# A change to a kernel

A Trainium2 kernel in raw Bass for eight cores. Each change is traced through the code before it is run; then its result is given, and at the end why.

## The inputs

From the reference program:

~~~python
kernel_name = 'mk_hybrid_d1_jaxref_1024_564f90'
~~~

The reference program's inputs, by name, type and shape, before any split over the cores:

~~~text
L0_attn_a_x: float32 [8, 4096, 1024]
L0_attn_a_Wq: float32 [2048, 1024]
L0_attn_a_Wkv_down: float32 [64, 1024]
L0_attn_a_Wk_up: float32 [2048, 64]
L0_attn_a_Wv_up: float32 [2048, 64]
L0_attn_a_Wo: float32 [1024, 2048]
L0_attn_b_q_w: float32 [1024, 1024]
L0_attn_b_q_b: float32 [1024]
L0_attn_b_k_w: float32 [1024, 1024]
L0_attn_b_k_b: float32 [1024]
L0_attn_b_v_w: float32 [1024, 1024]
L0_attn_b_v_b: float32 [1024]
L0_attn_b_out_w: float32 [1024, 1024]
L0_attn_b_out_b: float32 [1024]
L0_attn_b_proj: float32 [256, 64]
L0_attn_b_gamma: float32 [1024]
L0_attn_b_beta: float32 [1024]
L0_ffn_router_indices: int32 [2048, 2]
L0_ffn_routing_weights: float32 [2048, 8]
L0_ffn_gate_up_proj: float32 [8, 1024, 2048]
L0_ffn_gate_up_proj_bias: float32 [8, 2048]
L0_ffn_down_proj: float32 [8, 1024, 1024]
L0_ffn_down_proj_bias: float32 [8, 1024]
~~~

## The kernel

This version passes the check below. Parts that the changes do not touch are left out, as marked.

~~~python
import numpy as np
from contextlib import ExitStack
import concourse.bass as bass
import concourse.mybir as mybir
from concourse.bass_utils import run_bass_kernel_spmd
F32 = mybir.dt.float32
F16 = mybir.dt.float16
I32 = mybir.dt.int32
AX = mybir.AxisListType.X
AF = mybir.ActivationFunctionType
OP = mybir.AluOpType
NCORES = 8
T = 4096
D = 1024
NT = T // 128
# ... lines 16 to 18 left out
LN_EPS = 1e-5
# ... lines 20 to 22 left out
def build_routing(router_indices, routing_weights):
# ... lines 24 to 39 left out
    GT = len(rows) // 128
# ... lines 41 to 44 left out
    return dict(GT=GT, groups=groups, idx=np.ascontiguousarray(np.concatenate([gidx, didx], axis=1)),
                wtok=np.ascontiguousarray(wtok))
def build_program(rt):
    nc = bass.Bass("TRN2", target_bir_lowering=False)
    GT, groups = rt["GT"], rt["groups"]
# ... lines 50 to 70 left out
    dsc = lambda n, sh, dt=F32: nc.dram_tensor(n, sh, dt, kind="Internal").ap()
    xres = dsc("xres", [T, D])
# ... lines 73 to 78 left out
    with es:
        A1 = es.enter_context(nc.sbuf_tensor("A1", [128, 32768], F16))
        A2 = es.enter_context(nc.sbuf_tensor("A2", [128, 24576], F16))
        A3 = es.enter_context(nc.sbuf_tensor("A3", [128, 40960], F16))
        id_sb = es.enter_context(nc.sbuf_tensor("id_sb", [128, 128], F16))
        tri_sb = es.enter_context(nc.sbuf_tensor("tri_sb", [128, 128], F16))
        A4 = es.enter_context(nc.sbuf_tensor("A4", [128, 6656], F16))
# ... lines 86 to 91 left out
        wtk = es.enter_context(nc.sbuf_tensor("wtk", [128, 32], F32))
        st_a = es.enter_context(nc.sbuf_tensor("st_a", [128, 2 * 4 * 12], F32))
# ... lines 94 to 100 left out
        def v1(ar, c0, cols):
            return ar.ap()[:, c0:c0 + cols]
        def vf(ar, c0, cols_f32):
            return ar.ap().bitcast(F32)[:, c0 // 2:c0 // 2 + cols_f32]
# ... lines 105 to 112 left out
        xb_n = [v1(A2, 18432 + i * 1024, 1024) for i in range(4)] + \
               [v1(A3, 36864 + i * 1024, 1024) for i in range(4)]
        xt_n = [vf(A3, i * 2048, 1024) for i in range(8)]
        wq_stage = [v1(A3, 16384 + i * 1024, 1024) for i in range(16)]
        wo_stage = [v1(A3, i * 2048, 2048) for i in range(8)]
        woT = [v1(A3, 16384 + i * 1024, 1024) for i in range(8)]
        xr_n = [vf(A1, i * 2048, 1024) for i in range(4)]
        qab = [[v1(A4, 2560 + i * 2048 + j * 512, 512) for j in range(4)] for i in range(2)]
# ... lines 121 to 128 stand in the diff
        stf = [vf(A1, 24704 + j * 520, 260) for j in range(8)]
        st16b = [v1(A1, 28864 + j * 260, 260) for j in range(8)]
        st16r = [v1(A1, 30944 + i * 260, 260) for i in range(2)]
        att = [v1(A1, 31984, 512), v1(A4, 2048, 512)]
        MVB = vf(A1, 32496, 64)
        RSB = vf(A1, 32624, 32)
# ... lines 135 to 140 stand in the diff
        vwB = [v1(A2, c * 1024, 1024) for c in range(8)]
        owB = [v1(A2, 8192 + c * 1024, 1024) for c in range(8)]
        gmrf = vf(A2, 16384, 1024)
        btrf = vf(A2, 18432, 1024)
        obrf = vf(A2, 20480, 1024)
        atmB = v1(A2, 22528, 1024)
# ... lines 147 to 154 left out
        xiB = [vf(A3, 32768 + i * 2048, 1024) for i in range(2)]
        xoB = [vf(A3, 36864, 1024), vf(A3, 38912, 1024), xiB[1]]
        xnB = [v1(A4, i * 1024, 1024) for i in range(2)]
        RB = [vf(A4, 2560 + i * 2048, 1024) for i in range(2)]
        vbx = v1(A4, 4608, 1024)
        W1S = [v1(A1, 0, 16384), v1(A3, 16384, 16384)]
        W2S = [v1(A2, 8192 + i * 8192, 8192) for i in range(2)]
        b2S = [vf(A2, 4096 + i * 2048, 1024) for i in range(2)]
        xgS = [v1(A2, i * 1024, 1024) for i in range(4)] + [v1(A4, i * 1024, 1024) for i in range(2)]
# ... lines 164 to 170 stand in the diff
        uS = [vf(A1, 27264 + i * 1280, 640) for i in range(2)]
        sS = [vf(A1, 29824 + i * 1280, 640) for i in range(2)]
        sems = {}
        def S(name):
            if name not in sems:
                sems[name] = es.enter_context(nc.semaphore(name))
            return sems[name]
        pstage = vf(A1, 32256, 256)
# ... lines 179 to 185 stand in the diff
        NPAIR = A_HEADS // 2
        NIT = NPAIR * 8
# ... lines 188 to 190 left out
        FILL = []
        for _it in range(NIT + 1):
# ... lines 193 to 199 left out
            if 4 <= _it < NIT:
                _f += [("o", _it - 4, _h) for _h in range(2)]
            if _it == NIT:
                _f += [("o", _i, _h) for _i in range(NT - 4, NT) for _h in range(2)]
            FILL.append(_f)
        FG = [x for f in FILL for x in f]
# ... lines 206 to 214 stand in the diff
        NSLOT = 64
        NCH = NSLOT + 8
        TAIL = NSLOT - 8
        def has_x(s):
            return s % 2 == 0 and (s + 10) // 2 < NT
# ... lines 220 to 226 stand in the diff
                BF += [("at", _s)]
                BG += [("t", _s)]
            if _s + 2 < NSLOT:
                BG += [("q", _s + 2)]
            if 1 <= _s <= NSLOT:
                BG += [("a", _s - 1)]
# ... lines 233 to 238 left out
            if has_x(_s):
                BG += [("x", (_s + 10) // 2)]
            if _s + 1 < NSLOT:
                BF += [("f", 6 * (_s + 1) + _i) for _i in range(6)]
        BG_AT = {u: n for n, u in enumerate(BG)}
        BF_AT = {u: n for n, u in enumerate(BF)}
# ... lines 245 to 252 stand in the diff
            v.tensor_scalar(tt.bitcast(I32), vv.bitcast(I32), 1, None, OP.arith_shift_right).then_inc(S(sem), 1)
            v.wait_ge(S(sem), m + 1)
            v.tensor_scalar(yy.bitcast(I32), tt.bitcast(I32), -1, RSQRT_SEED, OP.mult, OP.add
                            ).then_inc(S(sem), 1)
            v.wait_ge(S(sem), m + 2)
            for r in range(3):
                v.tensor_tensor(tt, yy, yy, OP.mult).then_inc(S(sem), 1)
                v.wait_ge(S(sem), m + 3 * r + 3)
                v.scalar_tensor_tensor(tt, tt, -0.5, vv, OP.mult, OP.mult).then_inc(S(sem), 1)
                v.wait_ge(S(sem), m + 3 * r + 4)
                if r < 2:
                    v.scalar_tensor_tensor(yy, tt, 1.5, yy, OP.add, OP.mult).then_inc(S(sem), 1)
                    v.wait_ge(S(sem), m + 3 * r + 5)
        def dve_ln_rows(v, n, src, dst):
# ... lines 267 to 270 left out
            v.bn_aggr(mvR, bnR).then_inc(S("r_ag"), 1)
            v.wait_ge(S("r_ag"), n + 1)
            v.tensor_scalar(vvB, mvR[:, 1:2], LN_EPS, None, OP.add).then_inc(S("r_vv"), 1)
            v.wait_ge(S("r_vv"), n + 1)
            dve_rsqrt(v, "r_nr", 10 * n, vvB, yyB, ttB)
            v.scalar_tensor_tensor(rsR, ttB, 1.5, yyB, OP.add, OP.mult).then_inc(S("r_rs"), 1)
            v.wait_ge(S("r_rs"), n + 1)
            v.tensor_scalar(dst, src, mvR[:, 0:1], rsR, OP.subtract, OP.mult).then_inc(S("r_xn"), 1)
# ... lines 279 to 292 left out
        def gp_rows_ready(g, p):
# ... lines 294 to 297 left out
            if p == 1:
                g.wait_ge(S("b_v"), 2 * NT)
        def gp_rows_in(g, p, u0, u1):
            for u in range(u0, min(u1, GT)):
                if u >= NX:
                    g.wait_ge(S("f_tr"), p * GT + u - NX + 1)
                g.indirect_dma_start(xgS[u % NX], None, xnd, bass.IndirectOffsetOnAxis(idxT.ap()[:, u:u + 1], 0)
                                     ).then_inc(S(f"d_gx{u % NX}"), 16)
        def gp_rows_out(g, p):
            g.wait_ge(S("f_up"), (p + 1) * NJ)
            for q in range(4):
                g.wait_ge(S(f"d_ds{q}"), 16 * (p + 1) * n_of(q, 4, GT))
            for q in range(32):
                if q >= 8:
                    g.wait_ge(S("f_cb"), p * 16 + (q - 8) // 2 + 1)
                g.indirect_dma_start(dgS[q % 8], None, Dd,
                                     bass.IndirectOffsetOnAxis(idxT.ap()[:, GT + q:GT + q + 1], 0)
                                     ).then_inc(S(f"d_dg{q % 8}"), 16)
        def gp_program(g):
# ... lines 317 to 323 left out
            g.wait_ge(S("xb"), NT)
# ... lines 325 to 328 left out
            for e in range(N_EXP):
                if e >= 2:
                    g.wait_ge(S(f"d_cast{e % 2}"), 96 * (e // 2))
                for dst, src, parts in ((W1c, W1p, 4), (W2c, W2, 2)):
                    rows = D // parts
                    for q in range(parts):
                        if n > 0:
                            g.wait_ge(S("pv2"), 7 * n)
# ... lines 337 to 339 left out
            for i, w in enumerate((qw, kw, vw, ow)):
                for q in range(2):
                    g.wait_ge(S("pv2"), 7 * n)
# ... lines 343 to 348 left out
            def root(vv, c0, c1, n):
                yy, tt = yyP[:, c0:c1], ttP[:, c0:c1]
# ... lines 351 to 353 left out
                for r in range(3):
                    g.tensor_tensor(tt, yy, yy, OP.mult).then_inc(S("p_nr"), 1)
                    g.wait_ge(S("p_nr"), 12 * n + 4 * r + 2)
                    g.tensor_tensor(tt, tt, vv, OP.mult).then_inc(S("p_nr"), 1)
                    g.wait_ge(S("p_nr"), 12 * n + 4 * r + 3)
                    g.tensor_scalar(tt, tt, -0.5, 1.5, OP.mult, OP.add).then_inc(S("p_nr"), 1)
                    g.wait_ge(S("p_nr"), 12 * n + 4 * r + 4)
                    if r < 2:
                        g.tensor_tensor(yy, yy, tt, OP.mult).then_inc(S("p_nr"), 1)
                        g.wait_ge(S("p_nr"), 12 * n + 4 * r + 5)
# ... lines 364 to 370 stand in the diff
                                ).then_inc(S("b_pa"), 1)
                g.wait_ge(S("b_pa"), i + 1)
                g.tensor_tensor(r, r, obrf, OP.add).then_inc(S("b_pb"), 1)
                g.tensor_tensor(x, x, btrf, OP.add).then_inc(S("b_pr"), 1)
            g.wait_ge(S("b_obf"), 2)
            n, nv = 0, 0
            for s in range(1, NCH + 1):
# ... lines 378 to 380 left out
                if s % 2 == 1:
# ... lines 382 to 388 left out
                    for i in lanes:
                        if i == 0:
                            g.wait_ge(S("b_agi"), xin + 1)
                            g.tensor_scalar(vvP[:, 0:1], MVB[:, 2 * xin + 1:2 * xin + 2], LN_EPS, None, OP.add
                                            ).then_inc(S("p_vv"), 1)
                        else:
                            g.wait_ge(S("b_ago"), xout + 1)
                            g.tensor_scalar(vvP[:, 1:2], mvO[:, 1:2], LN2_EPS, None, OP.add).then_inc(S("p_vv"), 1)
# ... lines 397 to 400 left out
                    if xin is not None:
                        g.tensor_tensor(RSB[:, xin:xin + 1], yyP[:, 0:1], ttP[:, 0:1], OP.mult).then_inc(S("b_rs"), 1)
                    if xout is not None:
                        if xout > 0:
                            g.wait_ge(S("b_fin"), xout)
                        g.tensor_tensor(rsO, yyP[:, 1:2], ttP[:, 1:2], OP.mult).then_inc(S("b_ro"), 1)
                elif s >= 10 and (s - 10) // 2 < 16:
# ... lines 408 to 414 stand in the diff
                    root(vvP[:, 0:1], 0, 1, n)
                    n += 1
                    g.wait_ge(S("r_xn"), 16 + k)
                    g.tensor_tensor(rsR, yyP[:, 0:1], ttP[:, 0:1], OP.mult).then_inc(S("r_rs"), 1)
            gp_rows_in(g, 1, NX, GT)
            gp_rows_out(g, 1)
        def sp_w1(s, p, g, q):
            sl, e = (g + 1) % 2, groups[g][0]
            s.wait_ge(S(f"d_cast{e % 2}"), 96 * (e // 2 + 1))
            if g >= 2:
                s.wait_ge(S("f_up"), p * NJ + 8 * (g - 1))
            s.dma_start(out=W1S[sl].rearrange("p (k w) -> p k w", k=8)[:, 2 * q:2 * q + 2, :],
                        in_=W1c.rearrange("(a p) w -> a p w", p=128)[
                            groups[g][0] * 8 + 2 * q:groups[g][0] * 8 + 2 * q + 2, :, :].transpose([1, 0, 2])
                        ).then_inc(S(f"d_w1{sl}"), 16)
# ... lines 430 to 446 left out
        def sp_bw_in(s):
# ... lines 448 to 451 left out
            s.wait_ge(S("f_tr"), GT)
# ... lines 453 to 461 left out
        def sp_xc(s, p, i):
            if i >= 8:
                s.wait_ge(S(f"d_cs{i % 8}"), 16 * (p * 2 + 1))
            s.dma_start(out=xcS[i % 8], in_=xres[i * 128:(i + 1) * 128, :]).then_inc(S(f"d_xc{i % 8}"), 16)
        def sp_ffn(s, p):
            for g, (e, tile0, tiles, n, base) in enumerate(groups):
                if g + 2 < NGRP:
                    for q in range(4):
                        sp_w1(s, p, g + 2, q)
                elif g + 1 == NGRP:
# ... lines 472 to 478 stand in the diff
                    s.wait_ge(S("f_dev"), p * ND + 2 * u + 2)
                    s.dma_start(out=Dd[base + tt * 128:base + tt * 128 + m, :], in_=dsS[u % 4][0:m, :]).then_inc(S(f"d_ds{u % 4}"), 16)
                if g + 2 < NGRP:
                    sp_w2(s, p, g + 2)
# ... lines 483 to 505 stand in the diff
                             (wtk.ap()[:, :], wtok_in)):
                s.dma_start(out=dst, in_=src).then_inc(S("d_const"), 16)
            s.dma_start(out=pstage, in_=proj4).then_inc(S("d_const"), 16)
            for i in range(NT):
# ... lines 510 to 513 left out
            for i in range(NT + 3):
                if i < NT:
                    if i >= 4:
# ... lines 517 to 533 stand in the diff
                    s.wait_ge(S("fil_ev"), FG_AT[("o", k, 1)] + 1)
                    s.dma_start(out=xres[k * 128:(k + 1) * 128, :], in_=xr_n[k % 4]).then_inc(S(f"d_st{k % 4}"), 16)
                    if k < 16:
                        s.wait_ge(S("r_xn"), k + 1)
                        s.dma_start(out=xnd[k * 128:(k + 1) * 128, :], in_=xnB[k % 2]).then_inc(S(f"d_xn{k % 2}"), 16)
# ... lines 539 to 542 left out
            if NGRP > 1:
                for q in range(2):
                    sp_w1(s, 0, 1, q)
                sp_w2(s, 0, 1)
            sp_ffn(s, 0)
            def xo_in(i):
                if i >= 3:
# ... lines 550 to 560 stand in the diff
                if sl % 2 == 0:
                    i, k = (sl + 12) // 2, (sl - 10) // 2
                    if i < NT:
                        sp_xi(s, i)
# ... lines 565 to 568 left out
                elif sl >= 11:
                    k = (sl - 11) // 2
                    if k < 16:
                        s.wait_ge(S("r_xn"), 16 + k + 1)
                        s.dma_start(out=xnd[k * 128:(k + 1) * 128, :], in_=xnB[1]).then_inc(S(f"d_xn{k % 2}"), 16)
# ... lines 574 to 586 left out
                if sl == NSLOT + 3:
                    s.wait_ge(S("b_v"), 2 * NT)
                    for g in range(min(2, NGRP)):
                        sp_b2(s, 1, g)
                if sl == NCH - 1:
                    s.wait_ge(S("b_o"), 2 * NT)
# ... lines 593 to 595 left out
            for q in range(3):
                s.wait_ge(S(f"d_bst{q}"), 16 * n_of(q, 3, NT))
# ... lines 598 to 619 left out
        def b_pair(t, use):
            n = BF_AT[use]
            if n >= 2:
                kind, i = BF[n - 2]
                if kind == "at":
                    t.wait_ge(S("b_atm"), i + 1)
                else:
                    t.wait_ge(S("b_exp"), i + 1)
            return scp[n % 2].ap()
        def pe_b_x(t, i):
# ... lines 630 to 636 stand in the diff
            t.wait_ge(S("b_xev"), i + 1)
            bank = b_bank(t, ("v", n))
            xt = XTB[(i // 4) % 2]
# ... lines 640 to 740 left out
        def pe_b_tr(t, s):
            t.wait_ge(S("b_att"), 2 * s + 2)
            bank = b_bank(t, ("a", s)).bitcast(F16)
            for c in range(4):
                tr = t.transpose(bank[:, c * 128:(c + 1) * 128], att[s % 2][:, c * 128:(c + 1) * 128], id_sb.ap())
            tr.then_inc(S("b_tr"), 1)
# ... lines 747 to 756 left out
        def pe_ffn_rows_in(t, p, g):
            for u in range(groups[g][1], groups[g][1] + groups[g][2]):
                t.wait_ge(S(f"d_gx{u % NX}"), 16 * (p * n_of(u % NX, NX, GT) + u // NX + 1))
                if p * GT + u >= 2:
                    t.wait_ge(S("f_tev"), p * GT + u - 1)
                bank = pv[2 + u % 2].ap().bitcast(F16)
                for c in range(8):
                    tr = t.transpose(bank[:, c * 128:(c + 1) * 128], xgS[u % NX][:, c * 128:(c + 1) * 128],
                                     id_sb.ap())
                tr.then_inc(S("f_tr"), 1)
        def pe_ffn(t, p):
            for g, (e, tile0, tiles, n, base) in enumerate(groups):
                sl, w = (g + 1) % 2, (n + 1) // 2
                t.wait_ge(S(f"d_w1{sl}"), 64 * (p * n_of((sl + 1) % 2, 2, NGRP) + g // 2 + 1))
                t.wait_ge(S("f_tev"), p * GT + tile0 + tiles)
# ... lines 772 to 787 left out
                t.wait_ge(S(f"d_w2{g % 2}"), 16 * (p * n_of(g % 2, 2, NGRP) + g // 2 + 1))
                t.wait_ge(S("f_i"), p * NJ + 8 * (g + 1))
                if p == 1 and g == 0:
                    t.wait_ge(S("b_res"), 2 * NT)
# ... lines 792 to 802 left out
        def pe_b(t):
            t.wait_ge(S("d_bv"), 32)
            for i in range(4):
# ... lines 806 to 812 stand in the diff
                    pe_b_qk(t, s, w)
            t.wait_ge(S("d_bow"), 16)
            t.wait_ge(S("b_vbx"), 1)
            for half in range(2):
                bank = b_bank(t, ("b", half))
                for kc in range(8):
                    mm = t.matmul(bank, vbx[:, kc * 128:(kc + 1) * 128], owB[kc][:, half * 512:(half + 1) * 512],
                                  start=(kc == 0), stop=(kc == 7))
# ... lines 821 to 828 stand in the diff
                    pe_b_ato(t, s)
                if proj:
# ... lines 831 to 861 left out
        def pe_program(t):
# ... lines 863 to 866 left out
            for c in range(8):
                tr = t.transpose(bank[:, c * 64:(c + 1) * 64], kvst[0:64, c * 128:(c + 1) * 128],
                                 id_sb.ap()[0:64, 0:64])
            tr.then_inc(S("ptn"), 1)
            u += 1
            def rows_in(g, u):
                for q in range(4):
                    t.wait_ge(S("xb"), g * 4 + q + 1)
                    bank = ptn_fill(t, u)
                    for c in range(8):
                        tr = t.transpose(bank[:, c * 128:(c + 1) * 128],
                                         xb_n[(g * 4 + q) % 8][:, c * 128:(c + 1) * 128], id_sb.ap())
                    tr.then_inc(S("ptn"), 1)
# ... lines 880 to 888 left out
            def latent_rows(g, u):
                t.wait_ge(S("pre_a"), g + 1 + (8 if g > 3 else 0) + NPAIR * min(max(g - 4, 0), 2))
                bank = ptn_fill(t, u)
                for q in range(4):
                    kt = g * 4 + q
                    tr = t.transpose(bank[:, q * 64:(q + 1) * 64], latT2[0:64, kt * 128:(kt + 1) * 128],
                                     id_sb.ap()[0:64, 0:64])
                tr.then_inc(S("ptn"), 1)
# ... lines 897 to 929 left out
            def scores(x):
                it, kt = x // NT, x % NT
# ... lines 932 to 942 left out
            def piece(group, i):
                kind, a, b = group
                n = FG_AT[group]
                bank = pv[2 + n % 2].ap()
                if i == 0 and n >= 2:
                    t.wait_ge(S("fil_ev"), n - 1)
                if kind == "q":
                    mm = t.matmul(bank, GTh[i][:, b * 128:(b + 1) * 128], XT[a][i], start=(i == 0), stop=(i == 7))
                elif kind == "w":
                    t.wait_ge(S("d_wo"), 128)
                    for rr in range(8):
                        mm = t.transpose(bank.bitcast(F16)[:, rr * 128:(rr + 1) * 128],
                                         wo_stage[rr][:, a * 128:(a + 1) * 128], id_sb.ap())
                elif kind == "m":
                    hh, m = i // 2, i % 2
                    c = (a * 2 + hh) * 2 + m
                    if i == 0:
                        t.wait_ge(S("fil_ev"), FG_AT[("w", 4 * a + 3, 0)] + 1)
                    mm = t.matmul(bank[hh * 64:(hh + 1) * 64, :], vust[:, c * 64:(c + 1) * 64],
                                  woT[c % 8][:, b * 512:(b + 1) * 512], start=(m == 0), stop=(m == 1))
                else:
                    qb = a // 4
                    if i == 0:
                        t.wait_ge(S("ao"), 2 * NPAIR * (qb + 1))
                        t.wait_ge(S("fil_ev"), FG_AT[("m", NPAIR - 1, 1)] + 1)
                    mm = t.matmul(bank, aoT[qb % 2][i][:, (a % 4) * 128:(a % 4 + 1) * 128],
                                  MP[i][:, b * 512:(b + 1) * 512], start=(i == 0), stop=(i == NPAIR - 1))
                if i == PIECES[kind] - 1:
                    mm.then_inc(S("fil"), 1)
            scores(0)
            scores(1)
            for it in range(NIT):
                todo = [(x, i) for x in FILL[it] for i in range(PIECES[x[0]])]
                at = fill_at(it)
                for kt in range(NT):
# ... lines 978 to 983 stand in the diff
                        t.wait_ge(S("raw0"), it)
                    t.matmul(pv[0].ap(), latN[:, kt * 192 + 64:kt * 192 + 192], ex[:, 0:512],
                             start=(kt == 0), stop=(kt == NT - 1))
                    if kt == 0 and it >= 1:
                        t.wait_ge(S("raw1"), it)
                    mm = t.matmul(pv[1].ap(), latN[:, kt * 192:kt * 192 + 128], ex[:, 512:1024],
# ... lines 990 to 996 stand in the diff
            t.wait_ge(S("f_tev"), groups[0][2])
            for group in FILL[NIT]:
                for i in range(PIECES[group[0]]):
                    piece(group, i)
# ... lines 1001 to 1005 left out
        def act_ffn(a, p):
            def rows_in(g):
                if g >= 2:
                    a.wait_ge(S("f_up"), p * NJ + 8 * (g - 1))
                for tt in range(groups[g][2]):
                    u = groups[g][1] + tt
                    a.wait_ge(S("f_tr"), p * GT + u + 1)
# ... lines 1013 to 1027 left out
        def act_b_x(a, i):
            b = i // 4
            a.wait_ge(S("b_xt"), i + 1)
            if b >= 2:
                a.wait_ge(S("b_qk"), 16 * (b - 1))
                a.wait_ge(S("b_v"), 8 * (b - 1))
            a.copy(XTB[b % 2].rearrange("p (k w) -> p k w", k=8)[:, :, (i % 4) * 128:(i % 4 + 1) * 128],
                   pv[BG_AT[("x", i)] % 2].ap().bitcast(F16).rearrange("p (k w) -> p k w", k=8)
                   ).then_inc(S("b_xev"), 1)
# ... lines 1037 to 1082 left out
        def act_b_tr(a, s):
            b, j = s // 8, s % 8
            a.wait_ge(S("b_tr"), s + 1)
            if b >= 2:
                a.wait_ge(S("b_o"), 8 * (b - 1))
# ... lines 1088 to 1105 stand in the diff
                    act_b_ato(a, s)
                if 1 <= s <= NSLOT:
                    act_b_state(a, s - 1, 1)
# ... lines 1109 to 1114 stand in the diff
                    act_b_state(a, s, 0)
                if proj:
                    act_b_sq(a, s + 2, 0)
                if feat:
                    act_b_exp(a, s + 1, 2)
                if proj:
# ... lines 1121 to 1126 stand in the diff
                    act_b_exp(a, s + 1, 4)
                if has_x(s):
                    act_b_x(a, (s + 10) // 2)
                if feat:
                    act_b_exp(a, s + 1, 5)
        def act_program(a):
# ... lines 1133 to 1177 left out
            for x in range(NIT * NT):
                a.wait_ge(S("score"), x + 1)
                if x >= 6:
                    a.wait_ge(S("pv2"), (x - 6) // 2 + 1)
# ... lines 1182 to 1185 left out
        def dve_ffn(v, p):
            v.wait_ge(S("d_b1"), 16 * (p + 1))
            for g, (e, tile0, tiles, n, base) in enumerate(groups):
# ... lines 1189 to 1191 left out
                for j in range(9):
                    q = p * NJ + 8 * g + j
                    if j < 8:
# ... lines 1195 to 1198 left out
                        v.tensor_scalar(gS[q % 2][:, 0:2 * w].rearrange("p (x w) -> p x w", x=2),
                                        scp[0].ap().rearrange("p (x w) -> p x w", x=2)[:, :, 0:w],
                                        b1c[:, bg:bg + 1], 7.0, OP.add, OP.min).then_inc(S("f_g"), 1)
                        v.wait_ge(S("f_up"), q + 1)
                        v.tensor_scalar(uS[q % 2][:, 0:2 * w].rearrange("p (x w) -> p x w", x=2),
                                        scp[1].ap().rearrange("p (x w) -> p x w", x=2)[:, :, 0:w],
                                        b1c[:, bu:bu + 1], 7.0, OP.add, OP.min).then_inc(S("f_u"), 1)
                    if j > 0:
                        v.wait_ge(S("f_s"), q)
                        z = sS[(q - 1) % 2][:, 0:2 * w]
                        v.tensor_tensor(z, gS[(q - 1) % 2][:, 0:2 * w], z, OP.mult).then_inc(S("f_t"), 1)
                    if j < 8:
                        y = uS[q % 2][:, 0:2 * w]
                        v.wait_ge(S("f_u"), q + 1)
                        v.tensor_scalar(y, y, -7.0, 1.0, OP.max, OP.add).then_inc(S("f_c"), 1)
                    if j > 0:
                        v.wait_ge(S("f_t"), q)
                        v.wait_ge(S("f_c"), q)
                        v.tensor_tensor(ITT[g % 2][:, (j - 1) * 640:(j - 1) * 640 + 2 * w], uS[(q - 1) % 2][:, 0:2 * w],
                                        z, OP.mult).then_inc(S("f_i"), 1)
                    if p == 1 and g == 0:
                        dve_b_slot(v, NSLOT + 1 + j)
                v.wait_ge(S(f"d_b2{g % 2}"), 16 * (p * n_of(g % 2, 2, NGRP) + g // 2 + 1))
                for tt in range(tiles):
                    u, m = tile0 + tt, min(128, n - tt * 128)
                    if u >= 4:
                        v.wait_ge(S(f"d_ds{u % 4}"), 16 * (p * n_of(u % 4, 4, GT) + u // 4))
                    for half in range(2):
# ... lines 1227 to 1242 stand in the diff
            op.then_inc(S(sem), 1)
# ... lines 1244 to 1270 stand in the diff
            v.scalar_tensor_tensor(r, r, mvO[:, 0:1], gmrf, OP.subtract, OP.mult).then_inc(S("b_gm"), 1)
        def dve_b_final(v, i):
# ... lines 1273 to 1276 left out
            v.scalar_tensor_tensor(x, r, rsO, x, OP.mult, OP.add).then_inc(S("b_fin"), 1)
# ... lines 1278 to 1280 left out
        def dve_b_rows_out(v, i):
            v.wait_ge(S("r_rs"), 16 + i + 1)
            v.wait_ge(S(f"d_xn{(i + 1) % 2}"), 16 * (8 + (i + 1) // 2))
            v.tensor_scalar(xnB[1], xoB[i % 3], mvR[:, 0:1], rsR, OP.subtract, OP.mult).then_inc(S("r_xn"), 1)
        def dve_b_lin(v, s, w):
# ... lines 1286 to 1288 left out
            v.tensor_scalar(linB[s % 2][w], pv[BG_AT[("qk"[w], s)] % 2].ap(), 0.125,
                            (qb8, kb8)[w].ap()[:, s % 8:s % 8 + 1], OP.mult, OP.add).then_inc(S("b_lin"), 1)
        def dve_b_mask(v, s):
# ... lines 1292 to 1294 left out
            v.tensor_tensor(atmB.rearrange("p (x w) -> p x w", x=8),
                            scp[BF_AT[("at", s)] % 2].ap().rearrange("p (x w) -> p x w", x=8),
                            tri_sb.ap().unsqueeze(1).to_broadcast([128, 8, 128]), OP.mult).then_inc(S("b_atm"), 1)
        def dve_b_sum(v, s, p):
# ... lines 1299 to 1306 left out
            v.tensor_tensor(stf[j], pv[3].ap()[:, 0:260], stf[j], OP.add).then_inc(S("b_st"), 1)
# ... lines 1308 to 1318 left out
        def dve_b_res(v, n):
# ... lines 1320 to 1323 left out
            v.tensor_tensor(r, pv[BG_AT[("o", n)] % 2].ap(), r, OP.add).then_inc(S("b_res"), 1)
        def dve_b_slot(v, s):
# ... lines 1326 to 1354 left out
                dve_b_rows(v, done)
            if live:
# ... lines 1357 to 1375 stand in the diff
            for half in range(2):
# ... lines 1377 to 1385 stand in the diff
            v.tensor_copy(projT2.ap()[:, :], pstage).then_inc(S("pre"), 1)
            v.memset(neghalf.ap()[:, :], -0.5).then_inc(S("pre"), 1)
# ... lines 1388 to 1431 left out
            def pv_out(it):
                v.wait_ge(S("pv2"), (it + 1) * (NT // 2))
                if it > 0:
                    v.wait_ge(S("ao"), 2 * it)
                v.tensor_copy(raw[0], pv[0].ap()).then_inc(S("raw0"), 1)
                v.tensor_copy(raw[1], pv[1].ap()).then_inc(S("raw1"), 1)
            def divide(it):
                j, qb = it % NPAIR, it // NPAIR
                v.wait_ge(S("raw0"), it + 1)
                v.reciprocal(rec[0:64, :], raw[0][64:128, :]).then_inc(S("a_rcp"), 1)
                v.wait_ge(S("raw1"), it + 1)
                v.reciprocal(rec[64:128, :], raw[1][0:64, :]).then_inc(S("a_rcp"), 1)
                v.wait_ge(S("a_rcp"), 2 * (it + 1))
                for hh in range(2):
                    r0 = hh * 64
                    v.tensor_tensor(aoT[qb % 2][j][r0:r0 + 64, :], raw[hh][r0:r0 + 64, :],
                                    rec[r0:r0 + 64, :], OP.mult).then_inc(S("ao"), 1)
# ... lines 1449 to 1536 left out
~~~

## The check

Each version is built for the chip and then run in the instruction-level simulator with its race detector on. The run must end, and the outputs must be finite and agree with the reference within bounds. A version can fail by a data race, a semaphore race, a deadlock, NaN or inf, wrong values, a read of memory that it has not written, or a refusal by the build. The simulator fills memory that was never written with NaN and refuses most reads of bytes that still belong to an earlier tile. The race detector takes semaphore waits and drains, with what follows from them, as order. Queue order serves between TensorE's matmuls and transposes, except in the row-tile case below; on another engine it does not order a compute instruction's write after an earlier compute instruction's read, whatever the distance. It also counts as data races, when nothing orders them, two engines on one PSUM bank and 32-partition quadrant, reads included; two matmuls from different row tiles of one tiling mode into one bank and quadrant; and two Pool instructions in which different Q7 cores both read or both write the same 16 partitions, the cores being counted from each operand's start partition. A wait on an engine's compute instruction covers its earlier compute instructions. Most reads of SBUF or PSUM bytes last written under another tensor's name are refused, padding included.

## Change 1, to the kernel above

~~~diff
--- before.py
+++ after.py
@@ -121,8 +121,8 @@
         aoT = [[v1(A2, 17408 + i * 2048 + j * 512, 512) for j in range(4)] for i in range(2)]
         latT2 = v1(A3, 32768, 4096)
         expS = [v1(A3, 36864 + i * 1024, 1024) for i in range(4)] + [v1(A2, 21504 + i * 1024, 1024) for i in range(2)]
-        rec = vf(A3, 24576, 512)
-        raw = [vf(A3, 25600 + i * 1024, 512) for i in range(2)]
+        rec = vf(A2, 23552, 512)
+        raw = [vf(A2, 8192, 512), vf(A2, 15360, 512)]
         XTB = [v1(A1, i * 4096, 4096) for i in range(2)]
         vB = [v1(A1, 8192 + i * 4160, 4160) for i in range(2)]
         aTB = [v1(A1, 16512 + i * 4096, 4096) for i in range(2)]
@@ -135,6 +135,8 @@
         bnI, bnO, bnR = [st_a.ap()[:, i:i + 12] for i in (0, 12, 24)]
         mvO, mvR = [st_a.ap()[:, i:i + 2] for i in (36, 38)]
         vvB, yyB, ttB = [st_a.ap()[:, i:i + 1] for i in (40, 41, 42)]
+        vvF, yyF, ttF = [st_a.ap()[:, i:i + 4] for i in (52, 56, 60)]
+        bnF = [bnI, bnO, bnR, st_a.ap()[:, 64:76], st_a.ap()[:, 76:88]]
         vvP, yyP, ttP = [st_a.ap()[:, i:i + 2] for i in (44, 46, 48)]
         rsO, rsR = [st_a.ap()[:, i:i + 1] for i in (50, 51)]
         rcB = [vf(A1, 32752 + 8 * i, 4) for i in range(2)]
@@ -164,7 +166,7 @@
         NX = len(xgS)
         XgT = [v1(A3, i * 5120, 5120) for i in range(2)]
         ITT = [v1(A3, 10240, 5120), v1(A3, 32768, 5120)]
-        dgS = [v1(A3, i * 1024, 1024) for i in range(8)]
+        dgS = [v1(A3, 32768 + i * 1024, 1024) for i in range(8)]
         dsS = [v1(A1, 16384 + i * 1024, 1024) for i in range(4)]
         b1c = vf(A4, 2048, 128)
         gS = [vf(A1, 24704 + i * 1280, 640) for i in range(2)]
@@ -179,7 +181,7 @@
         NGRP = len(groups)
         NJ = NGRP * 8
         ND = 2 * GT
-        xcS = [vf(A1, i * 2048, 1024) for i in range(8)]
+        xcS = [vf(A1, c, 1024) for c in (4096, 6144, 12352, 14400, 20608, 22656)] + [vf(A4, 2560, 1024), vf(A1, 16512, 1024)]
         def n_of(slot, mod, total):
             return len(range(slot, total, mod))
         NG = NT // 4
@@ -206,9 +208,13 @@
         FG_AT = {x: n for n, x in enumerate(FG)}
         NFG = len(FG)
         PIECES = {"q": 8, "w": 1, "m": 4, "o": 4}
+        def q_first(it):
+            return it < NIT and FILL[it][0:1] != [] and FILL[it][0][0] == "q"
         def fill_at(it):
             n = sum(PIECES[x[0]] for x in FILL[it])
             spread = [kt for kt in range(6, 30) if kt % 3]
+            if q_first(it):
+                return [0, 0, 0] + (spread[19 - n:] if n <= 16 else list(range(NT - n + 3, NT)))
             if n <= 16:
                 return spread[16 - n:]
             return list(range(4, 8)) + list(range(NT - n + 4, NT)) if n > 20 else [4, 6, 8, 10] + list(range(12, n + 8))
@@ -220,7 +226,7 @@
         BG = []
         for _i in range(4):
             BG += [("x", _i), ("v", 2 * _i), ("v", 2 * _i + 1)]
-        BG += [("x", 4), ("q", 0), ("k", 0), ("q", 1), ("k", 1), ("b", 0), ("b", 1)]
+        BG += [("q", 0), ("k", 0), ("q", 1), ("k", 1), ("b", 0), ("b", 1), ("x", 4)]
         BF = [("f", _i) for _i in range(6)]
         for _s in range(NCH):
             if _s < NSLOT:
@@ -245,8 +251,10 @@
         def norms_of(s):
             i, k = (s + 11) // 2, (s - 9) // 2
             return (i if i < NT else None, k if 0 <= k < NT else None)
-        def xi_at(i):
-            return (i % 2, i // 2 + 1) if i < 6 else (0, i - 2)
+        def xn_of(i):
+            return xnB[i % 2] if i < 6 else xnB[0]
+        def rs_of(i):
+            return 1 if i < 4 else 2 if i < 6 else i - 3
         def kv_before(s):
             return 2 * s if s <= TAIL else 2 * TAIL + (s - TAIL)
         def dve_rsqrt(v, sem, m, vv, yy, tt):
@@ -364,7 +372,7 @@
             def prep(i):
                 x, r = xoB[i % 3], RB[i % 2]
                 g.wait_ge(S(f"d_bo{i % 3}"), 16 * (i // 3 + 1))
-                g.wait_ge(S("b_rs"), i + 1)
+                g.wait_ge(S("b_rs"), rs_of(i))
                 if i >= 2:
                     g.wait_ge(S("b_fin"), i - 1)
                 g.tensor_scalar(r, x, MVB[:, 2 * i:2 * i + 1], RSB[:, i:i + 1], OP.subtract, OP.mult
@@ -408,7 +416,7 @@
                     k = (s - 10) // 2
                     g.wait_ge(S("r_ag"), 16 + k + 1)
                     if n > 0 and norms_of(s - 1)[0] is not None:
-                        g.wait_ge(S("b_rs"), norms_of(s - 1)[0] + 1)
+                        g.wait_ge(S("b_rs"), rs_of(norms_of(s - 1)[0]))
                     g.tensor_scalar(vvP[:, 0:1], mvR[:, 1:2], LN_EPS, None, OP.add).then_inc(S("p_vv"), 1)
                     nv += 1
                     g.wait_ge(S("p_vv"), nv)
@@ -472,7 +480,7 @@
                     if p == 0:
                         sp_bw_in(s)
                     s.wait_ge(S("f_up"), (p + 1) * NJ)
-                    for i in range(8):
+                    for i in range(7):
                         sp_xc(s, p, i)
                 for tt in range(tiles):
                     u, m = tile0 + tt, min(128, n - tt * 128)
@@ -483,23 +491,22 @@
                     sp_b2(s, p, g + 2)
             if p == 0:
                 sp_b_consts(s)
+            for q in range(4):
+                s.wait_ge(S(f"d_ds{q}"), 16 * (p + 1) * n_of(q, 4, GT))
+            sp_xc(s, p, 7)
             dst = xres if p == 0 else out
             for i in range(16):
                 s.wait_ge(S("f_cb"), p * 16 + i + 1)
                 s.dma_start(out=dst[i * 128:(i + 1) * 128, :], in_=xcS[i % 8]).then_inc(S(f"d_cs{i % 8}"), 16)
                 if 8 <= i + 6 < 16:
+                    if p == 0 and i - 2 < 6:
+                        s.wait_ge(S("b_xn"), i - 1)
                     sp_xc(s, p, i + 6)
-                if p == 0 and i in (11, 12):
-                    s.wait_ge(S(f"d_cs{i - 11}"), 16)
-                    sp_xi(s, i - 11)
             for q in range(8):
                 s.wait_ge(S(f"d_cs{q}"), 32 * (p + 1))
         def sp_xi(s, i):
-            if i >= 6:
-                s.wait_ge(S("b_xn"), i)
-            elif i >= 2:
-                s.wait_ge(S("b_xn"), i - 1)
-            s.dma_start(out=xiB[xi_at(i)[0]], in_=xres[i * 128:(i + 1) * 128, :]).then_inc(S(f"d_bx{xi_at(i)[0]}"), 16)
+            s.wait_ge(S("b_xn"), i)
+            s.dma_start(out=xiB[0], in_=xres[i * 128:(i + 1) * 128, :]).then_inc(S("d_bx"), 16)
         def sp_program(s):
             for dst, src in ((id_sb.ap()[:, :], identity), (tri_sb.ap()[:, :], trimask),
                              (qb8.ap()[:, :], qbcol), (kb8.ap()[:, :], kbcol), (idxT.ap()[:, :], idx_in),
@@ -517,17 +524,14 @@
                         s.wait_ge(S(f"d_st{i % 4}"), 16 * (i // 4))
                     s.dma_start(out=xr_n[i % 4], in_=x_in[i * 128:(i + 1) * 128, :]).then_inc(S(f"d_x3{i % 4}"), 16)
                 if i == 24:
-                    for q in range(2):
+                    for q in range(4):
                         sp_w1(s, 0, 0, q)
                     if NGRP > 1:
                         for q in range(2, 4):
                             sp_w1(s, 0, 1, q)
                 if i == 31:
-                    s.wait_ge(S("pv2"), NIT * (NT // 2))
+                    s.wait_ge(S("ao"), 2 * NIT)
                     sp_w2(s, 0, 0)
-                    s.wait_ge(S("ao"), 2 * NIT)
-                    for q in range(2, 4):
-                        sp_w1(s, 0, 0, q)
                     s.dma_start(out=b1c, in_=b1cols).then_inc(S("d_b1"), 16)
                 if i >= 3:
                     k = i - 3
@@ -550,11 +554,8 @@
                     s.wait_ge(S(f"d_bst{i % 3}"), 16 * (i // 3))
                     if i - 3 < 16:
                         s.wait_ge(S("r_xn"), 16 + i - 2)
-                elif i == 2:
-                    s.wait_ge(S("b_xn"), 6)
                 s.dma_start(out=xoB[i % 3], in_=xres[i * 128:(i + 1) * 128, :]).then_inc(S(f"d_bo{i % 3}"), 16)
-            for i in range(2, 7):
-                sp_xi(s, i)
+            sp_xi(s, 6)
             for i in range(3):
                 xo_in(i)
             for sl in range(2, NCH + 1):
@@ -630,7 +631,7 @@
             t.wait_ge(S("b_xn"), i + 1)
             bank = b_bank(t, ("x", i)).bitcast(F16)
             for c in range(8):
-                tr = t.transpose(bank[:, c * 128:(c + 1) * 128], xnB[0][:, c * 128:(c + 1) * 128], id_sb.ap())
+                tr = t.transpose(bank[:, c * 128:(c + 1) * 128], xn_of(i)[:, c * 128:(c + 1) * 128], id_sb.ap())
             tr.then_inc(S("b_xt"), 1)
         def pe_b_v(t, n):
             i, half = n // 2, n % 2
@@ -806,7 +807,6 @@
                 pe_b_x(t, i)
                 pe_b_v(t, 2 * i)
                 pe_b_v(t, 2 * i + 1)
-            pe_b_x(t, 4)
             t.wait_ge(S("d_bqk"), 32)
             for s in range(2):
                 for w in range(2):
@@ -821,8 +821,11 @@
                 mm.then_inc(S("b_ob"), 1)
             for f in range(6):
                 pe_b_feat(t, 0, f)
-            t.wait_ge(S("b_one"), 2)
+            pe_b_x(t, 4)
+            t.wait_ge(S("b_one"), 1)
             for s in range(NSLOT + 1):
+                if s == 8:
+                    t.wait_ge(S("b_one"), 2)
                 live, proj, feat = s < NSLOT, s + 2 < NSLOT, s + 1 < NSLOT
                 if live:
                     pe_b_at(t, s)
@@ -978,6 +981,9 @@
                     x = it * NT + kt
                     if x + 2 < NIT * NT:
                         scores(x + 2)
+                    if kt == 0 and q_first(it):
+                        for i in range(3):
+                            piece(*todo[i])
                     t.wait_ge(S("exp"), x + 1)
                     ex = expS[x % 6]
                     if kt == 0 and it >= 1:
@@ -990,7 +996,7 @@
                                   start=(kt == 0), stop=(kt == NT - 1))
                     if kt % 2 == 1:
                         mm.then_inc(S("pv2"), 1)
-                    if kt in at:
+                    if kt in at and (kt > 0 or not q_first(it)):
                         piece(*todo[at.index(kt)])
             t.wait_ge(S("fil_ev"), FG_AT[("o", NT - 4, 0)])
             pe_ffn_rows_in(t, 0, 0)
@@ -1088,18 +1094,18 @@
             a.copy(aTB[b % 2][:, j * 512:(j + 1) * 512], pv[BG_AT[("a", s)] % 2].ap().bitcast(F16)[:, 0:512]
                    ).then_inc(S("b_aev"), 1)
         def act_b(a):
-            for q in range(8):
-                a.wait_ge(S(f"d_cs{q}"), 32)
             for i in range(4):
                 act_b_x(a, i)
                 act_b_v(a, 2 * i)
                 act_b_v(a, 2 * i + 1)
-            act_b_x(a, 4)
             for s in range(2):
                 for w in range(2):
                     act_b_sq(a, s, w)
             for f in range(6):
                 act_b_exp(a, 0, f)
+            for q in range(2):
+                a.wait_ge(S(f"d_cs{q}"), 32)
+            act_b_x(a, 4)
             for s in range(NCH):
                 live, proj, feat = s < NSLOT, s + 2 < NSLOT, s + 1 < NSLOT
                 if live:
@@ -1109,6 +1115,9 @@
                 if feat:
                     act_b_exp(a, s + 1, 0)
                     act_b_exp(a, s + 1, 1)
+                if s == 1:
+                    for q in range(4, 8):
+                        a.wait_ge(S(f"d_cs{q}"), 32)
                 if 1 <= s <= NSLOT:
                     act_b_tr(a, s - 1)
                 if live:
@@ -1121,6 +1130,9 @@
                     act_b_sq(a, s + 2, 1)
                 if feat:
                     act_b_exp(a, s + 1, 3)
+                if s == 0:
+                    for q in range(2, 4):
+                        a.wait_ge(S(f"d_cs{q}"), 32)
                 if s + 8 < 2 * NT:
                     act_b_v(a, s + 8)
                 if feat:
@@ -1227,16 +1239,19 @@
                         v.wait_ge(S("f_dn"), p * ND + 2 * u + half + 1)
                         v.tensor_tensor(dsS[u % 4][0:m, half * 512:(half + 1) * 512], pv[half].ap()[0:m, :],
                                         b2S[g % 2][0:m, half * 512:(half + 1) * 512], OP.add).then_inc(S("f_dev"), 1)
-            for i in range(16):
-                x = xcS[i % 8]
-                v.wait_ge(S(f"d_xc{i % 8}"), 16 * (p * 2 + i // 8 + 1))
-                for j in range(2):
-                    q = 2 * i + j
-                    v.wait_ge(S(f"d_dg{q % 8}"), 16 * (p * 4 + q // 8 + 1))
-                    v.scalar_tensor_tensor(x, dgS[q % 8], wtk.ap()[:, q:q + 1], x, OP.mult, OP.add
-                                           ).then_inc(S(("f_ca", "f_cb")[j]), 1)
-                    if j == 0:
-                        v.wait_ge(S("f_ca"), p * 16 + i + 1)
+            if p == 1:
+                for i in range(16):
+                    dve_combine(v, p, i)
+        def dve_combine(v, p, i):
+            x = xcS[i % 8]
+            v.wait_ge(S(f"d_xc{i % 8}"), 16 * (p * 2 + i // 8 + 1))
+            for j in range(2):
+                q = 2 * i + j
+                v.wait_ge(S(f"d_dg{q % 8}"), 16 * (p * 4 + q // 8 + 1))
+                v.scalar_tensor_tensor(x, dgS[q % 8], wtk.ap()[:, q:q + 1], x, OP.mult, OP.add
+                                       ).then_inc(S(("f_ca", "f_cb")[j]), 1)
+                if j == 0:
+                    v.wait_ge(S("f_ca"), p * 16 + i + 1)
         def dve_b_stats(v, src, bn, mv, sem, ag, n):
             for half in range(2):
                 op = v.bn_stats(bn[:, half * 6:half * 6 + 6], src[:, half * 512:(half + 1) * 512])
@@ -1244,27 +1259,32 @@
             v.wait_ge(S(sem), n)
             v.bn_aggr(mv, bn).then_inc(S(ag), 1)
         def dve_b_in(v, i):
-            v.wait_ge(S(f"d_bx{xi_at(i)[0]}"), 16 * xi_at(i)[1])
-            dve_b_stats(v, xiB[xi_at(i)[0]], bnI, MVB[:, 2 * i:2 * i + 2], "b_bni", "b_agi", i + 1)
+            v.wait_ge(S("d_bx"), 16 * (i - 5))
+            dve_b_stats(v, xiB[0], bnI, MVB[:, 2 * i:2 * i + 2], "b_bni", "b_agi", i + 1)
         def dve_b_out(v, i):
             v.wait_ge(S("b_res"), 2 * i + 2)
             if i > 0:
                 v.wait_ge(S("b_ro"), i)
             dve_b_stats(v, RB[i % 2], bnO, mvO, "b_bno", "b_ago", i + 1)
         def dve_b_apply(v, i):
-            v.wait_ge(S("b_rs"), i + 1)
-            if i >= 1:
+            v.wait_ge(S("b_rs"), rs_of(i))
+            if i >= 6:
                 v.wait_ge(S("b_xt"), i)
-            v.tensor_scalar(xnB[0], xiB[xi_at(i)[0]], MVB[:, 2 * i:2 * i + 1], RSB[:, i:i + 1],
+            elif i >= 2:
+                v.wait_ge(S("b_xt"), i - 1)
+            v.tensor_scalar(xn_of(i), xiB[0] if i >= 6 else xcS[i], MVB[:, 2 * i:2 * i + 1], RSB[:, i:i + 1],
                             OP.subtract, OP.mult).then_inc(S("b_xn"), 1)
         def dve_b_first(v, i):
-            dve_b_in(v, i)
-            v.wait_ge(S("b_agi"), i + 1)
-            v.tensor_scalar(vvB, MVB[:, 2 * i + 1:2 * i + 2], LN_EPS, None, OP.add).then_inc(S("b_vv"), 1)
-            v.wait_ge(S("b_vv"), i + 1)
-            dve_rsqrt(v, "b_nr", 10 * i, vvB, yyB, ttB)
-            v.scalar_tensor_tensor(RSB[:, i:i + 1], ttB, 1.5, yyB, OP.add, OP.mult).then_inc(S("b_rs"), 1)
-            dve_b_apply(v, i)
+            v.wait_ge(S("f_cb"), i + 1)
+            dve_b_stats(v, xcS[i], bnF[i % 5], MVB[:, 2 * i:2 * i + 2], "b_bni", "b_agi", i + 1)
+        def dve_b_roots(v, n, i0, i1):
+            vv, yy, tt = [x[:, 0:i1 - i0] for x in (vvF, yyF, ttF)]
+            v.wait_ge(S("b_agi"), i1)
+            v.tensor_scalar(vv, MVB[:, 2 * i0:2 * i1].rearrange("p (i w) -> p i w", w=2)[:, :, 1], LN_EPS, None, OP.add
+                            ).then_inc(S("b_vv"), 1)
+            v.wait_ge(S("b_vv"), n + 1)
+            dve_rsqrt(v, "b_nr", 10 * n, vv, yy, tt)
+            v.scalar_tensor_tensor(RSB[:, i0:i1], tt, 1.5, yy, OP.add, OP.mult).then_inc(S("b_rs"), 1)
         def dve_b_gamma(v, i):
             r = RB[i % 2]
             v.wait_ge(S("b_ago"), i + 1)
@@ -1357,19 +1377,29 @@
                 dve_b_sum(v, s, 1)
                 dve_b_attn(v, s, 1)
         def dve_b(v):
-            dve_b_first(v, 0)
-            for q in range(8):
-                v.wait_ge(S(f"d_cs{q}"), 32)
             v.wait_ge(S("d_bc"), 64)
             for j in range(8):
                 op = v.memset(stf[j], 0.0)
             op.then_inc(S("b_z"), 1)
-            for i in range(2):
-                v.memset(vB[i].rearrange("p (x w) -> p x w", w=65)[:, :, 64:65], 1.0).then_inc(S("b_one"), 1)
+            v.memset(vB[0].rearrange("p (x w) -> p x w", w=65)[:, :, 64:65], 1.0).then_inc(S("b_one"), 1)
             v.tensor_copy(vbx.rearrange("p (k w) -> p k w", k=8),
                           vbc.ap().unsqueeze(2).to_broadcast([128, 8, 128])).then_inc(S("b_vbx"), 1)
-            for i in range(1, 5):
+            for i in range(4):
+                dve_combine(v, 0, i)
                 dve_b_first(v, i)
+            dve_b_roots(v, 0, 0, 4)
+            dve_b_apply(v, 0)
+            for i in range(4, 6):
+                dve_combine(v, 0, i)
+                dve_b_first(v, i)
+                dve_b_apply(v, i - 3)
+            dve_b_roots(v, 1, 4, 6)
+            dve_b_apply(v, 3)
+            dve_combine(v, 0, 6)
+            for i in range(4, 6):
+                dve_b_apply(v, i)
+            for i in range(7, 9):
+                dve_combine(v, 0, i)
             for s in range(2):
                 for w in range(2):
                     dve_b_lin(v, s, w)
@@ -1377,9 +1407,14 @@
                 v.wait_ge(S("b_ob"), half + 1)
                 o = obrf[:, half * 512:(half + 1) * 512]
                 v.tensor_tensor(o, pv[BG_AT[("b", half)] % 2].ap(), o, OP.add).then_inc(S("b_obf"), 1)
-            dve_b_first(v, 5)
+            for i in range(9, 16):
+                dve_combine(v, 0, i)
             v.wait_ge(S("b_z"), 1)
             for s in range(NSLOT + 1):
+                if s == 1:
+                    for q in range(2, 4):
+                        v.wait_ge(S(f"d_cs{q}"), 32)
+                    v.memset(vB[1].rearrange("p (x w) -> p x w", w=65)[:, :, 64:65], 1.0).then_inc(S("b_one"), 1)
                 dve_b_slot(v, s)
         def dve_program(v):
             v.wait_ge(S("d_const"), 112)
~~~

### Trace

1. The hunks in order:
- `rec`, `raw` move from A3 to A2 columns 23552, 8192 and 15360.
- New four-wide `vvF`/`yyF`/`ttF` and `bnF` views in `st_a`.
- `dgS` moves from A3 0..8192 to A3 32768..40960.
- `xcS` moves from A1 0..16384 to six A1 slices, one A4 slice and A1 16512.
- `q_first` and `fill_at` put three fill pieces at kt 0.
- BG order puts ("x", 4) after ("b", 1).
- `xn_of` and `rs_of` replace `xi_at`; Pool waits on `b_rs` use `rs_of`.
- `sp_ffn` issues seven `sp_xc`, then waits for all `d_ds`, then issues the eighth; `sp_xi` uses one buffer and semaphore `d_bx`.
- SP loads all four W1 quarters of group 0 at i == 24; W2 waits on `ao`.
- PE takes pe_b_x(4) later and splits the `b_one` wait.
- ACT's `d_cs` waits are spread out.
- DVE's pass 0 combine moves into `dve_b`, with grouped roots and a late memset of `vB[1]`.

2. `raw` and `rec`. `vf(ar, c0, n)` covers 2n F16 columns. `raw[0]` = A2 8192..9216, `raw[1]` = 15360..16384, `rec` = 23552..24576. `expS[4..5]` are A2 21504..23552 and end where `rec` begins. `aoT` spans 17408..21504. `W2S[0]` is A2 8192..16384 and covers both raw tiles; `s.wait_ge(S("ao"), 2 * NIT)` precedes `sp_w2(s, 0, 0)`, and `ao` counts the multiplies that read `raw` and `rec`. The phase A users of A2 below 17408 sit in left-out lines 105 to 112, so that part cannot be judged.

3. W1 for group 0 goes to slot (0+1)%2 = 1, A3 16384..32768. The old second half waited for `ao` because `raw` and `rec` lived at A3 24576..27648. They have left, so the removed wait has lost that reason. `woT` ends at 24576, and its readers, the "m" pieces, precede every "o" piece; at i = 24 SP has already waited for a `fil_ev` of k = 20. That closes.

4. `st_a` has 96 columns. `vvF` 52..56, `yyF` 56..60, `ttF` 60..64, `bnF[3]` 64..76, `bnF[4]` 76..88 all fit. `vvP`, `yyP`, `ttP`, `rsO`, `rsR` use 44..52, so nothing collides. `bnF[i % 5]` returns to `bnI` at i = 5. bn_aggr of i = 0 read it, and dve_b_roots(0) waited `b_agi` >= 4 before that. Ordered.

5. `b_rs` counts. Roots call 0 gives 1 and covers columns 0..3; call 1 gives 2 and covers 4..5; Pool then adds one for each i >= 6, so i = 6 makes 3. `rs_of(0)` = 1, `rs_of(5)` = 2, `rs_of(6)` = 3. Consistent. `b_vv` is 1 then 2, and `b_nr` has base 0 then 10, which matches the spacing in `dve_rsqrt`.

6. `dgS` now overlaps `ITT[1]` (A3 32768..37888). Can a gather land while a down matmul still reads `ITT[1]`? `gp_rows_out` waits for `f_up` and then for every `d_ds{q}` of the pass. The last store follows the last `f_dev`, which follows the last `f_dn`. That orders it. For `xoB` and `xiB`, SP loads only after its waits on `f_cb` up to 16, the last reads of `dgS` in pass 0.

7. `xcS` in F16 columns:
- [0] A1 4096..6144, [1] 6144..8192
- [2] 12352..14400, [3] 14400..16448
- [4] 20608..22656, [5] 22656..24704
- [6] A4 2560..4608, [7] A1 16512..18560

The neighbours during the FFN are `W1S[0]` A1 0..16384, `dsS` A1 16384 + i*1024 (16384..20480), and `gS` from 24704. Slots 0, 1 and 2 lie inside `W1S[0]`, and the `f_up` wait at (p+1)*NJ precedes their loads. Slots 4 and 5 lie between `dsS` and `gS`. Slot 7 overlaps `dsS[0..2]`, and the new `d_ds` waits stand before `sp_xc(s, p, 7)`.

8. Does slot 3 stay clear of `dsS[0]`? `vf(A1, 14400, 1024)` is F32 columns 7200..8224. `dsS[0]` = `v1(A1, 16384, 1024)` begins at F32 column 8192. The two share F32 8192..8224, that is F16 16384..16448, or 128 bytes per partition. The old `xcS[7]` ended exactly at 16384, so this overlap is new.

9. Is that overlap ordered? In `sp_ffn` at g + 1 == NGRP, SP waits `f_up` >= (p+1)*NJ and runs `for i in range(7): sp_xc(s, p, i)`. For i = 3, `if i >= 8` adds no wait. The DMA to `xcS[3]` therefore starts as soon as the last up matmul is done. The same group's tile loop comes only afterwards: `s.wait_ge(S("f_dev"), p * ND + 2 * u + 2)`, then the store from `dsS[u % 4]`.

On DVE, for each tile of that group, `dsS[u % 4][0:m, half * 512:...]` is written after `d_ds{u % 4}` of the previous use and after `f_dn`. Neither follows `d_xc3`, whose first waiter is `dve_combine(v, p, 3)`, later in the stream. For a last-group tile with u % 4 == 0 and half 0, DVE writes columns 16384..16896 of `dsS[0]` while the load of `xcS[3]` writes 16384..16448. Nothing orders the two writes.

10. Might the last group hold no tile with u % 4 == 0? Each pass gathers 32 tiles of expert rows, and slices of 640 columns allow five tiles per group; the exact grouping is in left-out lines 24 to 44. A last group of four or five tiles always has such a u. A shorter one still leaves the previous store from `dsS[0]`: SP issued it and has not waited for `d_ds0` before the load. The Trainium skill's DMA page says that DMAs through one queue are not ordered and that only the completion semaphore orders them. The waits inside `sp_bw_in` are partly left out, but they stand before the last group's own DVE writes and stores and so cannot order those. It also runs only for p == 0, while pass 1 has the same pattern.

11. The late `d_ds` waits of `sp_ffn` come after `sp_xc(3)` and protect only slot 7. The waits in `gp_rows_out` guard `dgS`. Neither reaches the load of slot 3.

12. Remaining places, briefly. `RB[0]` against `xcS[6]`: prep(0) waits `d_bo0`, and SP issues that load after all `d_cs` waits. `vB[1]` against `xcS[2..3]`: DVE waits `d_cs2` and `d_cs3` before the memset, and ACT waits for both in slot 0 before act_b_v(8). `xnB[i % 2]`: for i >= 2 the apply waits `b_xt` >= i - 1, so transpose i - 2 is done. `sp_xc(i + 6)` reloads slots 0..5 after `b_xn` >= i - 1, which follows the apply that reads the slot. In `dve_b`, combine(8) needs `b_xn` 1, given by apply(0) earlier; combine(15) needs `d_cs7` from store 7, whose `f_cb` 8 comes earlier. No cycle appears in the printed lines.

13. Weighing: the 64-column overlap of `xcS[3]` with `dsS[0]` is met first, in the last FFN group of pass 0, and no semaphore orders it on any schedule. It may also spoil values, but the race detector would report the unordered accesses first. The forecast is a data race.

Verdict before the run: it fails with a data race (chance of passing: 4 in 100).

### Result

The version failed with a data race.

~~~text
RaceCondition: Single-core race (core 0)
WRITE(A1) without proper synchronization with prior op WRITE(A1) that updates d_xc3 to 16, but this WRITE only waited on d_xc3 >= 0. The prior op is SDMA packets on HWDGE queue of SP (qSPDynamicHW) engines 0,1,2,3,4,5,6,7,8,9,10,11,12,13,14,15 (#207 on engine 0).
Prior Instruction I-2830 :  SP DMACopy out=[dt.float32@A1_set+7200:[[16384, 128], [1, 1024]]] in=[dt.float32@xres_set+393216:[[1024, 128], [1, 1024]]] queue=qSPDynamicHW mode=Copy oob_is_err=True cce_op=AluOpType.bypass single_packet=False ant_dge_precooked=True  update:S[d_xc3]+=16
Current Instruction I-38141 : DVE TensorTensor out=[dt.float16@A1_set+16384:[[32768, 128], [1, 512]]] in=[dt.float32@pv0_set:[[512, 128], [1, 512]], dt.float32@A2_set+3072:[[12288, 128], [1, 512]]] op=AluOpType.add  update:S[f_dev]++1
~~~

## Trying a fix

Steps 8 and 9 found this: I-2830, updating `d_xc3`, fills `xcS[3]` from F32 7200 to 8224, while DVE's I-38141 writes `dsS[0]` at F16 16384. Sliding `dsS` to 16512, aTB[0]'s exact span, clears slot 3; slot 2 cannot slide down into `vB[0]`.

~~~diff
--- before.py
+++ after.py
@@ -168,5 +168,5 @@
         ITT = [v1(A3, 10240, 5120), v1(A3, 32768, 5120)]
         dgS = [v1(A3, 32768 + i * 1024, 1024) for i in range(8)]
-        dsS = [v1(A1, 16384 + i * 1024, 1024) for i in range(4)]
+        dsS = [v1(A1, 16512 + i * 1024, 1024) for i in range(4)]
         b1c = vf(A4, 2048, 128)
         gS = [vf(A1, 24704 + i * 1280, 640) for i in range(2)]
~~~

`dsS` now spans A1 16512..20608: above the end of `xcS[3]` at 16448 and touching `xcS[4]` only at its start, 20608. Slot 7 covers exactly `dsS[0]` and `dsS[1]`, behind the `d_ds` waits. The newly used 20480..20608 belongs to `aTB[0]`, idle by then; its phase A tenants stand in left-out lines and are likely finished. A second fault hidden in the many moved waits is the larger risk. Chance of passing: 77 in 100.

The patched version passed the check.

The run confirms that `dsS` at 16512 clears the race in both passes and that no second fault shows in the simulator; the patched version was not run on a chip. The patch cures the fault: the bytes become disjoint, no wait is added and no part of the change is given up. The forecast's phase A tenants of 20480..20608 were a guess at left-out lines. No other printed place needs the same mend.

## Why change 1 failed

The rule is the check's: only semaphore waits and drains, with what follows from them, order a DMA's write against a DVE write. Before the change the old `xcS[7]` ended exactly where `dsS` began, so these lines needed no wait.

A chip can be harmed too (not run): if the DVE write comes last, the end of `xcS[3]` holds expert output; if the load lands between the DVE write and the store's read, the store sends residual values.

The trace in hindsight. Steps 8 and 9 decided it: the overlap, then the missing wait. Step 2 left the A2 users below 17408 open because lines are left out; the patched version keeps those views. Step 10 rests on grouping that is not printed: its "32 tiles" is the `range(32)` of output gathers, while the input tile count `GT` is not shown. The result settles that the last group did have a tile with u % 4 == 0, since SP reaches the load only after its `f_dev` waits for the earlier groups. Step 10 is also too broad on one queue: within one ring a later packet's write does come after an earlier packet's read; across engines nothing is ordered. The same pattern in pass 1, named there, is gone in the patched version too.

To carry over. When a change scatters equal-sized buffers over gaps in a shared arena, write each one's start and end columns next to those of every buffer live at the same time. Where two overlap, look for the semaphore waits or drains, direct or through a chain, that order every access of the one against every conflicting access of the other.
